# A change to a kernel

A Trainium2 kernel in Tile for eight cores. Each change is traced through the code before it is run; then its result is given, and at the end why.

## The inputs

From the reference program:

~~~python
kernel_name = 'mk_vit_tower_d1_tok_img1024_r4_361add'
~~~

The reference program's inputs, by name, type and shape, before any split over the cores:

~~~text
x: bfloat16 [16, 1, 1024, 256]
L0_tok_W1: bfloat16 [256, 128]
L0_tok_b1: bfloat16 [128]
L0_tok_W2: bfloat16 [128, 1]
L0_tok_b2: bfloat16 [1]
L0_attn_W_k: bfloat16 [256, 256]
L0_attn_W_v: bfloat16 [256, 256]
L0_attn_W_q: bfloat16 [256, 256]
L0_ffn_W1: bfloat16 [8, 1024, 256]
L0_ffn_b1: bfloat16 [8, 1024]
L0_ffn_W2: bfloat16 [8, 256, 1024]
L0_ffn_b2: bfloat16 [8, 256]
~~~

## The kernel

This version passes the check below.

~~~python
import concourse.bass as bass
import concourse.tile as tile
from concourse import mybir
from concourse.libnrt import PhysicalAddress, get_dma_mask_from_physical, logical_to_physical_core_id
from concourse.masks import make_identity
F32 = mybir.dt.float32
BF = mybir.dt.bfloat16
AF = mybir.ActivationFunctionType
OP = mybir.AluOpType
ET = mybir.EngineType
T = 16
D = 256
NH = 16
HW = 1024
def input_shard_spec():
    c = ("core_a", "core_b", "hbm")
    return {
        "x": (None, None, c, None),
        "L0_ffn_W1": (c, None, None),
        "L0_ffn_b1": (c, None),
        "L0_ffn_W2": (c, None, None),
        "L0_ffn_b2": (c, None),
    }
def kernel(tc, ins, outs):
    nc = tc.nc
    x = ins["x"]
    out = outs[0]
    PE, ACT, DVE, POOL = nc.tensor, nc.scalar, nc.vector, nc.gpsimd
    BATCHES = [(0, 3), (3, 6), (6, 9), (9, 11), (11, 12), (12, 13), (13, 14), (14, 15), (15, 16)]
    GROUPS = [(0, 2), (2, 4), (4, 6), (6, 8), (8, 10), (10, 12), (12, 14), (14, 15), (15, 16)]
    from contextlib import ExitStack
    with ExitStack() as es:
        es.enter_context(nc.allow_low_precision(reason="bf16 state and activations"))
        cp = es.enter_context(tc.sbuf_pool(name="const", bufs=1))
        sp = es.enter_context(tc.sbuf_pool(name="state", bufs=2))
        wp = es.enter_context(tc.sbuf_pool(name="work", bufs=2))
        xs = cp.tile([128, T, D], BF, name="xs")
        xv = x[:, 0, :, :].rearrange("t b d -> b t d")
        wn = cp.tile([128, 3, 2, D], BF, name="wn")
        w1 = cp.tile([128, 8, D], BF, name="w1")
        w2 = cp.tile([128, 2, 1024], BF, name="w2")
        b1 = cp.tile([128, 8], BF, name="b1")
        b2 = cp.tile([1, D], BF, name="b2")
        def ldx(eng, i):
            eng.dma_start(out=xs[:, 4 * i:4 * i + 4, :], in_=xv[:, 4 * i:4 * i + 4, :])
        def ldw(eng, i):
            nm = ("L0_attn_W_k", "L0_attn_W_q", "L0_attn_W_v")[i]
            eng.dma_start(out=wn[:, i], in_=ins[nm][:, :].rearrange("(c p) d -> p c d", p=128))
        ident = cp.tile([128, 128], BF, name="ident")
        nident = cp.tile([128, 128], BF, name="nident")
        eps = cp.tile([128, 1], F32, name="eps")
        sel = cp.tile([128, 128], BF, name="sel")
        mhalf = cp.tile([128, 4], F32, name="mhalf")
        scr = cp.tile([128, 1], F32, name="scr")
        wT = cp.tile([128, 2, 3 * D], BF, name="wT")
        xnT = cp.tile([128, 2, T * 128], BF, name="xnT")
        qs = cp.tile([128, T, D], BF, name="qs")
        kn = cp.tile([128, T, D], BF, name="kn")
        mg = cp.tile([128, 3 * D], BF, name="mg")
        mall = cp.tile([128, 8, 3 * D], BF, name="mall")
        ybuf = cp.tile([128, T, D], BF, name="ybuf")
        recv = cp.tile([128, 7, T, D], BF, name="recv")
        hbuf = cp.tile([128, T, D], BF, name="hbuf")
        st = cp.tile([128, T, 6], F32, name="st")
        mv = cp.tile([128, T, 2], F32, name="mv")
        rs = cp.tile([128, T], F32, name="rs")
        ks = cp.tile([128, T, 32], F32, name="ks")
        st2 = cp.tile([128, T, 6], F32, name="st2")
        mv2 = cp.tile([128, T, 2], F32, name="mv2")
        ve2 = cp.tile([128, T], F32, name="ve2")
        rs2 = cp.tile([128, T], F32, name="rs2")
        nb2 = cp.tile([128, T], F32, name="nb2")
        w2T = cp.tile([128, 8, D], BF, name="w2T")
        kb = cp.tile([128, T, D], BF, name="kb")
        kr = cp.tile([128, T, 32], BF, name="kr")
        cs = cp.tile([1, D], F32, name="cs")
        chi = cp.tile([1, D], F32, name="chi")
        clo = cp.tile([1, D], BF, name="clo")
        groups = [list(range(8))]
        es.enter_context(tc.manual_schedule(engines={ET.PE, ET.Activation, ET.DVE, ET.Pool}))
        for i in range(2):
            nc.sync.dma_start(out=xs[:, 2 * i:2 * i + 2, :], in_=xv[:, 2 * i:2 * i + 2, :])
        ldw(nc.scalar, 0)
        ldx(nc.sync, 1)
        ldx(nc.scalar, 2)
        ldw(nc.sync, 2)
        ldx(nc.sync, 3)
        ldw(nc.sync, 1)
        nc.sync.dma_start(out=w2[:], in_=ins["L0_ffn_W2"][0].rearrange("(c p) o -> p c o", p=128))
        nc.sync.dma_start(out=w1[:], in_=ins["L0_ffn_W1"][0].rearrange("(c p) d -> p c d", p=128))
        nc.sync.dma_start(out=b1[:], in_=ins["L0_ffn_b1"][0].rearrange("(c p) -> p c", p=128))
        nc.sync.dma_start(out=b2[:], in_=ins["L0_ffn_b2"][:, :])
        DVE.memset(eps[:], 1e-5)
        ACT.activation(scr[:], eps[:], AF.Sqrt)
        make_identity(nc, ident[:])
        DVE.tensor_scalar(nident[:], ident[:], -1.0, None, OP.mult)
        POOL.memset(sel[:], 0.0)
        POOL.memset(sel[0:2, :], 1.0)
        POOL.memset(mhalf[:], -0.5)
        POOL.memset(mg[:, 2 * D:], 0.0)
        def recipk(b):
            kf = ks[:, 4 * b:4 * b + 4, :].rearrange("p t n -> p (t n)")
            DVE.tensor_scalar(kf, kf, 1e-6, None, OP.add)
            DVE.reciprocal(kr[:, 4 * b:4 * b + 4, :].rearrange("p t n -> p (t n)"), kf)
        def knmul(b):
            DVE.tensor_tensor(
                kn[:, 4 * b:4 * b + 4, :].rearrange("p t (c j n) -> p (t c) j n", c=2, j=8),
                kb[:, 4 * b:4 * b + 4, :].rearrange("p t (c j n) -> p (t c) j n", c=2, j=8),
                kr[:, 4 * b:4 * b + 4, :].rearrange("p t (c n) -> p (t c) n", c=2).unsqueeze(2).broadcast_to([128, 8, 8, NH]),
                OP.mult)
        with tc.psum_pool(name="ps0", bufs=2) as p0:
            def wtrans(m, eng):
                for kc in range(2):
                    pt = p0.tile([128, 2, 2, 128], BF, name="pt")
                    for c in range(2):
                        PE.transpose(pt[:, 0, c, :], wn[:, m, c, kc * 128:(kc + 1) * 128], ident[:])
                    o_ = wT[:, kc, m * D:(m + 1) * D].rearrange("p (c j n) -> p c j n", c=2, j=8)
                    i_ = pt[:, 0].rearrange("p c (n j) -> p c j n", j=8)
                    if eng is ACT:
                        ACT.copy(o_, i_)
                    else:
                        DVE.tensor_copy(o_, i_)
            POOLXN = (3, 5, 7, 9, 11)
            POOLSQ = (1, 2, 3, 4)
            pks = {}
            xns = {}
            sqs = {}
            def d1(u):
                for t in (2 * u, 2 * u + 1):
                    DVE.bn_stats(st[:, t, :], xs[:, t, :])
                for t in (2 * u, 2 * u + 1):
                    DVE.bn_aggr(mv[:, t, :], st[:, t, :])
                ACT.activation(rs[:, 2 * u:2 * u + 2], mv[:, 2 * u:2 * u + 2, 1], AF.Sqrt, bias=eps[:, 0:1])
            def d2(u):
                DVE.reciprocal(rs[:, 2 * u:2 * u + 2], rs[:, 2 * u:2 * u + 2])
                for t in (2 * u, 2 * u + 1):
                    xn = wp.tile([128, D], BF, name="xn", bufs=6)
                    if t in POOLXN:
                        xc = wp.tile([128, D], F32, name="xc")
                        POOL.tensor_tensor(xc[:], xs[:, t, :], mv[:, t, 0:1].broadcast_to([128, D]), OP.subtract)
                        POOL.tensor_tensor(xn[:], xc[:], rs[:, t:t + 1].broadcast_to([128, D]), OP.mult)
                    else:
                        DVE.tensor_scalar(xn[:], xs[:, t, :], mv[:, t, 0:1], rs[:, t:t + 1], OP.subtract, OP.mult)
                    xns[t] = xn
            def x1(u):
                t0 = 2 * u
                pt = p0.tile([128, 2, 2, 128], BF, name="pt")
                for i in range(2):
                    for kc in range(2):
                        PE.transpose(pt[:, i, kc, :], xns[t0 + i][:, kc * 128:(kc + 1) * 128], ident[:])
                ACT.copy(xnT[:, :, t0 * 128:(t0 + 2) * 128].rearrange("p k (i b) -> p i k b", i=2), pt[:])
            def proj(u, m):
                pk = p0.tile([128, 2, D], F32, name="pk", bufs=3)
                for i in range(2):
                    t = 2 * u + i
                    for kc in range(2):
                        PE.matmul(pk[:, i, :], xnT[:, kc, t * 128:(t + 1) * 128], wT[:, kc, m * D:(m + 1) * D], start=kc == 0, stop=kc == 1)
                return pk
            def kcopy(u):
                ACT.copy(kb[:, 2 * u:2 * u + 2, :], pks[u][:])
            def sqr(u):
                sqs[u] = wp.tile([128, 2, D], BF, name="sq", bufs=4)
                kv = kb[:, 2 * u:2 * u + 2, :]
                (POOL if u in POOLSQ else DVE).tensor_tensor(sqs[u][:], kv, kv, OP.mult)
            def knorm(b):
                kp = p0.tile([128, 128], F32, name="kp", bufs=1)
                for i in range(2):
                    sv = sqs[2 * b + i][:].rearrange("p t (c j n) -> p j t c n", c=2, j=8)
                    for j in range(8):
                        PE.matmul(kp[:, i * 64:(i + 1) * 64].rearrange("p (t c n) -> p t c n", t=2, c=2), ident[:], sv[:, j], start=j == 0 and i == 0, stop=j == 7, skip_group_check=True)
                kf = ks[:, 4 * b:4 * b + 4, :].rearrange("p t n -> p (t n)")
                ACT.activation(kf, kp[:], AF.Sqrt)
            def m_trans(u):
                p = p0.tile([128, 2, 2, 128], BF, name="pt")
                for c in range(2):
                    for hc in range(2):
                        PE.transpose(p[:, c, hc, :], w2[:, hc, (2 * u + c) * 128:(2 * u + c + 1) * 128], ident[:])
                DVE.tensor_copy(w2T[:, 2 * u:2 * u + 2, :].rearrange("p c (h o) -> p c h o", h=2), p[:])
            warm = p0.tile([128, 512], F32, name="warm", bufs=1)
            for i in range(24):
                PE.matmul(warm[:, 0:128], ident[:], nident[:], start=True, stop=True, skip_group_check=True)
            d1(0)
            wtrans(0, ACT)
            d1(1)
            for u in range(8):
                d2(u)
                if u + 2 < 8:
                    d1(u + 2)
                x1(u)
                if u >= 1:
                    pks[u - 1] = proj(u - 1, 0)
                if u >= 2:
                    kcopy(u - 2)
                if u >= 3:
                    sqr(u - 3)
                if u == 5:
                    knorm(0)
                    wtrans(2, DVE)
                if u == 7:
                    knorm(1)
            pks[7] = proj(7, 0)
            sqr(5)
            wtrans(1, DVE)
            kcopy(6)
            recipk(0)
            kcopy(7)
            sqr(6)
            knorm(2)
            sqr(7)
            knmul(0)
            m_trans(0)
            knorm(3)
            q0 = proj(0, 1)
            DVE.tensor_copy(qs[:, 0:2, :], q0[:])
            m_trans(1)
            m_trans(2)
            m_trans(3)
        ACT.activation(scr[:], eps[:], AF.Silu)
        p1 = es.enter_context(tc.psum_pool(name="p1", bufs=1))
        S = [None, None]
        Q = {}
        dps = {}
        def bj(ap):
            return ap.rearrange("p (j n) -> p j n", j=8).unsqueeze(2).broadcast_to([128, 8, 8, NH])
        def v4(ap):
            return ap.rearrange("p (j i n) -> p j i n", j=8, i=8)
        def vproj(t):
            for h in range(2):
                d = p1.tile([128, 128], F32, name=f"dps{h}")
                for kc in range(2):
                    PE.matmul(d[:], xnT[:, kc, t * 128:(t + 1) * 128], wT[:, kc, 2 * D + h * 128:2 * D + (h + 1) * 128], start=kc == 0, stop=(kc == 1 and t == 0), skip_group_check=True)
                dps[t, h] = d
        qp = {}
        def qproj(u):
            p = p1.tile([128, 2, D], F32, name="qp")
            for i in range(2):
                t = 2 * u + i
                for kc in range(2):
                    PE.matmul(p[:, i, :], xnT[:, kc, t * 128:(t + 1) * 128], wT[:, kc, D:2 * D], start=kc == 0, stop=kc == 1)
            qp[u] = p
        def qcopy(u):
            ACT.copy(qs[:, 2 * u:2 * u + 2, :], qp[u][:])
        sqp = {}
        sls = {}
        def qred(t, h):
            if h == 0:
                sqp[t] = p1.tile([128, D], F32, name="sqp")
            for j in range(8):
                PE.matmul(sqp[t][:, h * 128:(h + 1) * 128], ident[:], Q[t, h][:, j * 128:(j + 1) * 128], start=(h == 0 and j == 0), stop=j == 7, skip_group_check=True)
        def silu(t):
            sl = wp.tile([128, D], BF, name="sl")
            sc = wp.tile([128, D], BF, name="sc")
            src = sqp[t][:].rearrange("p (c i n) -> p c i n", c=2, i=8)
            ACT.activation(sl[:].rearrange("p (c n i) -> p c i n", c=2, i=8), src, AF.Silu)
            ACT.copy(sc[:].rearrange("p (c n i) -> p c i n", c=2, i=8), src)
            sls[t] = (sl, sc)
        os_ = {}
        def post_o(t):
            os_[t] = wp.tile([128, D], BF, name="o")
            DVE.tensor_tensor(os_[t][:], sls[t][0][:], sls[t][1][:], OP.mult)
        def post_h(t):
            DVE.tensor_tensor(hbuf[:, t, :], os_[t][:], xs[:, t, :], OP.add)
        def post_s(t):
            DVE.bn_stats(st2[:, t, :], hbuf[:, t, :])
        def post_a(t):
            DVE.bn_aggr(mv2[:, t, :], st2[:, t, :])
        def group_of(t):
            for (a, b) in GROUPS:
                if a <= t < b:
                    return a, b
        def post_v(t):
            a, b = group_of(t)
            if t == b - 1:
                DVE.tensor_scalar(ve2[:, a:b], mv2[:, a:b, 1], 1e-5, None, OP.add)
                power(a, b)
        def post_n(t):
            a, b = group_of(t)
            if t == a:
                DVE.scalar_tensor_tensor(nb2[:, a:b], mv2[:, a:b, 0], -1.0, rs2[:, a:b], OP.mult, OP.mult)
        def power(a, b):
            POOL.tensor_tensor(rs2[:, a:b], ve2[:, a:b], mhalf[:, 0:b - a], OP.pow)
        hns = {}
        pts = {}
        hTs = {}
        zs = {}
        def hnorm(t, eng):
            hn = wp.tile([128, D], BF, name="hn")
            if eng is DVE:
                DVE.tensor_scalar(hn[:], hbuf[:, t, :], mv2[:, t, 0:1], rs2[:, t:t + 1], OP.subtract, OP.mult)
            else:
                ACT.activation(hn[:], hbuf[:, t, :], AF.Identity, bias=nb2[:, t:t + 1], scale=rs2[:, t:t + 1])
            hns[t] = hn
        def htrans(t):
            pt = p1.tile([128, 4, 2, 128], BF, name="pt")
            for kc in range(2):
                PE.transpose(pt[:, 0, kc, :], hns[t][:, kc * 128:(kc + 1) * 128], ident[:])
            pts[t] = pt
        def hcopy(t):
            hT = wp.tile([128, 2, 128], BF, name="hT")
            ACT.copy(hT[:], pts[t][:, 0])
            hTs[t] = hT
        def zmm(t):
            g = t // 2
            z = p1.tile([128, 512], F32, name="z")[:, 0:D]
            PE.matmul(z, ident[:], hbuf[:, t, :], start=True, stop=False)
            PE.matmul(z, sel[:], mall[:, g, 2 * D:], start=False, stop=False)
            for kc in range(2):
                PE.matmul(z, hTs[t][:, kc, :], mall[:, g, kc * D:(kc + 1) * D], start=False, stop=kc == 1)
            zs[t] = z
        def ycopy(t):
            ACT.copy(ybuf[:, t, :], zs[t])
        P = {}
        U = {}
        dd = {}
        A = {}
        def mulP(t, h):
            P[h] = wp.tile([128, HW], BF, name=f"P{h}", bufs=1)
            for c in range(2):
                r = slice(c * 512, (c + 1) * 512)
                k = kn[:, t, h * 128 + c * 64:h * 128 + (c + 1) * 64].rearrange("p (j n) -> p j n", j=4).unsqueeze(2).broadcast_to([128, 4, 8, NH])
                DVE.tensor_tensor(P[h][:, r].rearrange("p (j i n) -> p j i n", j=4, i=8), S[h][:, r].rearrange("p (j i n) -> p j i n", j=4, i=8), k, OP.mult)
        def red(t, h):
            for j in range(8):
                PE.matmul(dps[t, h][:], nident[:], P[h][:, j * 128:(j + 1) * 128], start=False, stop=j == 7, skip_group_check=True)
        def delta(t, h):
            dd[h] = wp.tile([128, 128], BF, name=f"d{h}")
            ACT.copy(dd[h][:], dps[t, h][:])
        def mulU(t, h):
            U[h] = wp.tile([128, HW], BF, name=f"U{h}")
            DVE.tensor_tensor(
                v4(U[h][:]), dd[h][:].rearrange("p (i n) -> p i n", i=8).unsqueeze(1).broadcast_to([128, 8, 8, NH]),
                bj(kn[:, t, h * 128:(h + 1) * 128]), OP.mult)
        def addS():
            for c in range(2):
                A[0, c] = p1.tile([128, 512], F32, name=f"A{c}")
                PE.matmul(A[0, c][:], ident[:], S[0][:, c * 512:(c + 1) * 512], start=True, stop=False)
        def addU():
            for c in range(2):
                PE.matmul(A[0, c][:], ident[:], U[0][:, c * 512:(c + 1) * 512], start=False, stop=True)
        def addV():
            A[1] = wp.tile([128, HW], BF, name="A1")
            DVE.tensor_tensor(A[1][:], S[1][:], U[1][:], OP.add)
        def tanh(t, h):
            Sn = sp.tile([128, HW], BF, name=f"S{h}", bufs=3)
            if t == 0:
                ACT.activation(Sn[:], U[h][:], AF.Tanh)
            elif h == 0:
                for c in range(2):
                    ACT.activation(Sn[:, c * 512:(c + 1) * 512], A[0, c][:], AF.Tanh)
            else:
                for c in range(2):
                    ACT.activation(Sn[:, c * 512:(c + 1) * 512], A[1][:, c * 512:(c + 1) * 512], AF.Tanh)
            S[h] = Ss[t, h] = Sn
        Ss = {}
        def mulQ(t, h, eng):
            Q[t, h] = wp.tile([128, HW], BF, name=f"Q{h}", bufs=3)
            eng.tensor_tensor(v4(Q[t, h][:]), v4(Ss[t, h][:]), bj(qs[:, t, h * 128:(h + 1) * 128]), OP.mult)
        def m_mm(hc):
            p = p1.tile([128, 512], F32, name=f"A{hc}")
            for c in range(8):
                PE.matmul(p[:, 0:D], w1[:, c, hc * 128:(hc + 1) * 128], w2T[:, c, :], start=c == 0, stop=c == 7)
            ACT.copy(mg[:, hc * D:(hc + 1) * D], p[:, 0:D])
        pb = {}
        def m_bias():
            pb[0] = p1.tile([128, 512], F32, name="z")
            for c in range(8):
                PE.matmul(pb[0][0:1, 0:D], b1[:, c:c + 1], w2T[:, c, :], start=c == 0, stop=c == 7)
        def m_bias2():
            DVE.tensor_tensor(cs[:], pb[0][0:1, 0:D], b2[:], OP.add)
            DVE.tensor_copy(mg[0:1, 2 * D:], cs[:])
            DVE.tensor_copy(chi[:], mg[0:1, 2 * D:])
            DVE.tensor_tensor(clo[:], cs[:], chi[:], OP.subtract)
            nc.sync.dma_start(out=mg[1:2, 2 * D:], in_=clo[:])
        with tc.collective(replica_groups=groups, shared_outs=[mall[:], recv[:]], sems=1 + len(BATCHES)) as cc:
            def m_send():
                cc.remote_dma_broadcast_einops(mall[:], mg[:], remote_sem=cc.sems[0], repeat="R p f -> S p R f")
                cc.wait_inc(cc.sems[0], 16, acquire=[mall[:]])
            def send(bi):
                t0, t1 = BATCHES[bi]
                sem = cc.sems[1 + bi]
                for arm in tc.SwitchCoreId([ET.Pool, ET.SP], n=256):
                    rank = arm.logical % 8
                    node = arm.node_id_4
                    base = arm.logical - rank
                    phys = [logical_to_physical_core_id(base + r, node) for r in range(8)]
                    if rank != 0:
                        dst = PhysicalAddress.from_phys(phys[0])
                        cc.remote_dma(
                            recv[:, rank - 1, t0:t1, :], ybuf[:, t0:t1, :], remote_sem=sem,
                            pid=dst.pnc, routing_id=dst.rid,
                            dma_engine_mask=get_dma_mask_from_physical(phys[rank], phys[0]))
                    else:
                        inc = sum(bin(get_dma_mask_from_physical(phys[r], phys[0])).count("1") for r in range(1, 8))
                        cc.wait_inc(sem, inc, acquire=[recv[:, :, t0:t1, :]])
                        ov = out[t0:t1].rearrange("t b d -> b t d")
                        nc.sync.dma_start(out=ov[0:128], in_=ybuf[:, t0:t1, :])
                        for t in range(t0, t1):
                            nc.sync.dma_start(out=out[t, 128:].rearrange("(r p) d -> p r d", p=128), in_=recv[:, :, t, :])
            done = [0]
            QDVE = (9,)
            def do_y(u):
                ycopy(u)
                if u == BATCHES[done[0]][1] - 1:
                    send(done[0])
                    done[0] += 1
            vproj(0)
            for t in range(T):
                last = t == T - 1
                hn_t, hc_t, y_t = t - 5, t - 6, t - 6
                if t > 0:
                    mulP(t, 0)
                    red(t, 0)
                if t >= 3:
                    post_a(t - 3)
                if hn_t >= 0:
                    post_n(hn_t)
                if hc_t >= 0:
                    htrans(hc_t)
                if t > 0:
                    mulP(t, 1)
                    red(t, 1)
                    addS()
                if t >= 3:
                    post_v(t - 3)
                if t >= 2:
                    silu(t - 2)
                delta(t, 0)
                if hc_t >= 0:
                    hcopy(hc_t)
                if hn_t >= 0:
                    hnorm(hn_t, ACT)
                if 1 <= t <= 7:
                    qcopy(t)
                delta(t, 1)
                if y_t >= 1:
                    do_y(y_t - 1)
                if t >= 2:
                    post_o(t - 2)
                mulU(t, 0)
                if t >= 2:
                    post_h(t - 2)
                mulU(t, 1)
                if t > 0:
                    addU()
                    addV()
                if t - 1 in QDVE:
                    mulQ(t - 1, 1, DVE)
                if t >= 2:
                    post_s(t - 2)
                if t in (0, 2, 4):
                    recipk(t // 2 + 1)
                if t in (1, 3, 5):
                    knmul(t // 2 + 1)
                tanh(t, 0)
                tanh(t, 1)
                if t == 0:
                    m_mm(0)
                    m_mm(1)
                    m_bias()
                if t == 1:
                    m_bias2()
                mulQ(t, 0, DVE if last else POOL)
                if t not in QDVE:
                    mulQ(t, 1, DVE if last else POOL)
                if hc_t >= 0:
                    zmm(hc_t)
                if t + 1 < T:
                    vproj(t + 1)
                if t <= 6:
                    qproj(t + 1)
                if t == 1:
                    m_send()
                if t >= 1:
                    qred(t - 1, 0)
                    qred(t - 1, 1)
            htrans(10)
            post_a(13)
            post_v(13)
            hnorm(11, DVE)
            silu(14)
            do_y(9)
            hcopy(10)
            zmm(10)
            htrans(11)
            post_o(14)
            post_h(14)
            qred(15, 0)
            qred(15, 1)
            post_s(14)
            do_y(10)
            hcopy(11)
            zmm(11)
            post_a(14)
            silu(15)
            post_v(14)
            hnorm(12, DVE)
            htrans(12)
            post_o(15)
            post_h(15)
            hnorm(13, DVE)
            post_s(15)
            hcopy(12)
            do_y(11)
            post_a(15)
            zmm(12)
            post_v(15)
            htrans(13)
            hnorm(14, DVE)
            hcopy(13)
            do_y(12)
            zmm(13)
            htrans(14)
            hnorm(15, DVE)
            hcopy(14)
            do_y(13)
            zmm(14)
            htrans(15)
            hcopy(15)
            do_y(14)
            zmm(15)
            do_y(15)
~~~

## The check

Each version is built for the chip and then run in the instruction-level simulator with its race detector on. The run must end, and the outputs must be finite and agree with the reference within bounds. A version can fail by a data race, a semaphore race, a deadlock, NaN or inf, wrong values, a read of memory that it has not written, or a refusal by the build. The simulator fills memory that was never written with NaN and refuses most reads of bytes that still belong to an earlier tile. Tile gives a tile its slot at its first write; tiles of one tag take their slots in the order in which the code first writes them, while other ready work may be reordered; a deadlock over slots is found when the kernel is built. The race detector takes semaphore waits and drains, with what follows from them, as order. Queue order serves between TensorE's matmuls and transposes, except in the row-tile case below; on another engine it does not order a compute instruction's write after an earlier compute instruction's read, whatever the distance. It also counts as data races, when nothing orders them, two engines on one PSUM bank and 32-partition quadrant, reads included; two matmuls from different row tiles of one tiling mode into one bank and quadrant; and two Pool instructions in which different Q7 cores both read or both write the same 16 partitions, the cores being counted from each operand's start partition. A wait on an engine's compute instruction covers its earlier compute instructions. Most reads of SBUF or PSUM bytes last written under another tensor's name are refused, padding included.

## Change 1, to the kernel above

~~~diff
--- before.py
+++ after.py
@@ -53,7 +53,13 @@
         mhalf = cp.tile([128, 4], F32, name="mhalf")
         scr = cp.tile([128, 1], F32, name="scr")
         wT = cp.tile([128, 2, 3 * D], BF, name="wT")
+        xT = cp.tile([128, 2, T * 128], BF, name="xT")
         xnT = cp.tile([128, 2, T * 128], BF, name="xnT")
+        cdiag = cp.tile([128, 128], BF, name="cdiag")
+        coff = cp.tile([128, 128], BF, name="coff")
+        dg = cp.tile([128, T, 128], BF, name="dg")
+        sd = cp.tile([128, T], F32, name="sd")
+        wr = cp.tile([128, 2, 3 * D], BF, name="wr")
         qs = cp.tile([128, T, D], BF, name="qs")
         kn = cp.tile([128, T, D], BF, name="kn")
         mg = cp.tile([128, 3 * D], BF, name="mg")
@@ -73,16 +79,14 @@
         w2T = cp.tile([128, 8, D], BF, name="w2T")
         kb = cp.tile([128, T, D], BF, name="kb")
         kr = cp.tile([128, T, 32], BF, name="kr")
-        cs = cp.tile([1, D], F32, name="cs")
-        chi = cp.tile([1, D], F32, name="chi")
         clo = cp.tile([1, D], BF, name="clo")
         groups = [list(range(8))]
         es.enter_context(tc.manual_schedule(engines={ET.PE, ET.Activation, ET.DVE, ET.Pool}))
         for i in range(2):
             nc.sync.dma_start(out=xs[:, 2 * i:2 * i + 2, :], in_=xv[:, 2 * i:2 * i + 2, :])
         ldw(nc.scalar, 0)
-        ldx(nc.sync, 1)
-        ldx(nc.scalar, 2)
+        ldx(nc.scalar, 1)
+        ldx(nc.sync, 2)
         ldw(nc.sync, 2)
         ldx(nc.sync, 3)
         ldw(nc.sync, 1)
@@ -94,13 +98,15 @@
         ACT.activation(scr[:], eps[:], AF.Sqrt)
         make_identity(nc, ident[:])
         DVE.tensor_scalar(nident[:], ident[:], -1.0, None, OP.mult)
+        POOL.memset(coff[:], -1.0 / D)
+        DVE.tensor_tensor(cdiag[:], ident[:], coff[:], OP.add)
         POOL.memset(sel[:], 0.0)
         POOL.memset(sel[0:2, :], 1.0)
         POOL.memset(mhalf[:], -0.5)
         POOL.memset(mg[:, 2 * D:], 0.0)
         def recipk(b):
             kf = ks[:, 4 * b:4 * b + 4, :].rearrange("p t n -> p (t n)")
-            DVE.tensor_scalar(kf, kf, 1e-6, None, OP.add)
+            DVE.scalar_tensor_tensor(ks[:, 4 * b:4 * b + 4, :], sd[:, 4 * b:4 * b + 4].unsqueeze(2).broadcast_to([128, 4, 32]), 1e-6, ks[:, 4 * b:4 * b + 4, :], OP.mult, OP.add)
             DVE.reciprocal(kr[:, 4 * b:4 * b + 4, :].rearrange("p t n -> p (t n)"), kf)
         def knmul(b):
             DVE.tensor_tensor(
@@ -108,113 +114,173 @@
                 kb[:, 4 * b:4 * b + 4, :].rearrange("p t (c j n) -> p (t c) j n", c=2, j=8),
                 kr[:, 4 * b:4 * b + 4, :].rearrange("p t (c n) -> p (t c) n", c=2).unsqueeze(2).broadcast_to([128, 8, 8, NH]),
                 OP.mult)
+        def diag(t, eng):
+            if eng is POOL:
+                POOL.tensor_tensor(dg[:, t, :], ident[:], rs[:, t:t + 1].broadcast_to([128, 128]), OP.mult)
+            else:
+                DVE.tensor_scalar(dg[:, t, :], ident[:], rs[:, t:t + 1], None, OP.mult)
+        def strans(u, pt):
+            for i in range(2):
+                t = 2 * u + i
+                for kc in range(2):
+                    PE.matmul(pt[:, i, kc, :], xs[:, t, kc * 128:(kc + 1) * 128], dg[:, t, :], start=(i == 0 and kc == 0), stop=True, skip_group_check=True)
+        def scopy(u, pt, eng):
+            o_ = xnT[:, :, 2 * u * 128:(2 * u + 2) * 128].rearrange("p k (i b) -> p i k b", i=2)
+            (ACT.copy if eng is ACT else DVE.tensor_copy)(o_, pt)
         with tc.psum_pool(name="ps0", bufs=2) as p0:
-            def wtrans(m, eng):
+            POOLSQ = (0, 1, 3, 4, 6)
+            ACTSQ = (2, 5)
+            pks = {}
+            sqs = {}
+            wps = {}
+            def wtr(m):
+                wps[m] = p0.tile([128, 2, 2, 128], BF, name="pt", bufs=3)
                 for kc in range(2):
-                    pt = p0.tile([128, 2, 2, 128], BF, name="pt")
                     for c in range(2):
-                        PE.transpose(pt[:, 0, c, :], wn[:, m, c, kc * 128:(kc + 1) * 128], ident[:])
-                    o_ = wT[:, kc, m * D:(m + 1) * D].rearrange("p (c j n) -> p c j n", c=2, j=8)
-                    i_ = pt[:, 0].rearrange("p c (n j) -> p c j n", j=8)
-                    if eng is ACT:
-                        ACT.copy(o_, i_)
-                    else:
-                        DVE.tensor_copy(o_, i_)
-            POOLXN = (3, 5, 7, 9, 11)
-            POOLSQ = (1, 2, 3, 4)
-            pks = {}
-            xns = {}
-            sqs = {}
-            def d1(u):
+                        PE.transpose(wps[m][:, kc, c, :], wn[:, m, c, kc * 128:(kc + 1) * 128], ident[:])
+            def wcp(m, kc, eng):
+                o_ = wr[:, kc, m * D:(m + 1) * D].rearrange("p (c j n) -> p c j n", c=2, j=8)
+                i_ = wps[m][:, kc].rearrange("p c (n j) -> p c j n", j=8)
+                (ACT.copy if eng is ACT else DVE.tensor_copy)(o_, i_)
+            def wcen(m):
+                p = p0.tile([128, 2, D], F32, name="pk", bufs=4)
+                for kc in range(2):
+                    for k2 in range(2):
+                        PE.matmul(p[:, kc, :], (cdiag if k2 == kc else coff)[:], wr[:, k2, m * D:(m + 1) * D], start=k2 == 0, stop=k2 == 1)
+                ACT.copy(wT[:, :, m * D:(m + 1) * D], p[:])
+            def stats(u):
                 for t in (2 * u, 2 * u + 1):
                     DVE.bn_stats(st[:, t, :], xs[:, t, :])
+            def aggr(u):
                 for t in (2 * u, 2 * u + 1):
                     DVE.bn_aggr(mv[:, t, :], st[:, t, :])
-                ACT.activation(rs[:, 2 * u:2 * u + 2], mv[:, 2 * u:2 * u + 2, 1], AF.Sqrt, bias=eps[:, 0:1])
-            def d2(u):
-                DVE.reciprocal(rs[:, 2 * u:2 * u + 2], rs[:, 2 * u:2 * u + 2])
-                for t in (2 * u, 2 * u + 1):
-                    xn = wp.tile([128, D], BF, name="xn", bufs=6)
-                    if t in POOLXN:
-                        xc = wp.tile([128, D], F32, name="xc")
-                        POOL.tensor_tensor(xc[:], xs[:, t, :], mv[:, t, 0:1].broadcast_to([128, D]), OP.subtract)
-                        POOL.tensor_tensor(xn[:], xc[:], rs[:, t:t + 1].broadcast_to([128, D]), OP.mult)
-                    else:
-                        DVE.tensor_scalar(xn[:], xs[:, t, :], mv[:, t, 0:1], rs[:, t:t + 1], OP.subtract, OP.mult)
-                    xns[t] = xn
-            def x1(u):
-                t0 = 2 * u
-                pt = p0.tile([128, 2, 2, 128], BF, name="pt")
+            def stdv(b):
+                ACT.activation(sd[:, 4 * b:4 * b + 4], mv[:, 4 * b:4 * b + 4, 1], AF.Sqrt, bias=eps[:, 0:1])
+            pts0 = {}
+            def xtr(u):
+                pts0[u] = p0.tile([128, 2, 2, 128], BF, name="pt", bufs=3)
                 for i in range(2):
                     for kc in range(2):
-                        PE.transpose(pt[:, i, kc, :], xns[t0 + i][:, kc * 128:(kc + 1) * 128], ident[:])
-                ACT.copy(xnT[:, :, t0 * 128:(t0 + 2) * 128].rearrange("p k (i b) -> p i k b", i=2), pt[:])
-            def proj(u, m):
-                pk = p0.tile([128, 2, D], F32, name="pk", bufs=3)
+                        PE.transpose(pts0[u][:, i, kc, :], xs[:, 2 * u + i, kc * 128:(kc + 1) * 128], ident[:])
+            def xcp(u, eng):
+                o_ = xT[:, :, 2 * u * 128:(2 * u + 2) * 128].rearrange("p k (i b) -> p i k b", i=2)
+                (ACT.copy if eng is ACT else DVE.tensor_copy)(o_, pts0[u][:])
+            def kproj(u):
+                pk = p0.tile([128, 2, D], F32, name="pk", bufs=4)
                 for i in range(2):
                     t = 2 * u + i
                     for kc in range(2):
-                        PE.matmul(pk[:, i, :], xnT[:, kc, t * 128:(t + 1) * 128], wT[:, kc, m * D:(m + 1) * D], start=kc == 0, stop=kc == 1)
-                return pk
+                        PE.matmul(pk[:, i, :], xT[:, kc, t * 128:(t + 1) * 128], wT[:, kc, 0:D], start=kc == 0, stop=kc == 1)
+                pks[u] = pk
             def kcopy(u):
                 ACT.copy(kb[:, 2 * u:2 * u + 2, :], pks[u][:])
-            def sqr(u):
                 sqs[u] = wp.tile([128, 2, D], BF, name="sq", bufs=4)
                 kv = kb[:, 2 * u:2 * u + 2, :]
-                (POOL if u in POOLSQ else DVE).tensor_tensor(sqs[u][:], kv, kv, OP.mult)
-            def knorm(b):
+                if u in ACTSQ:
+                    ACT.activation(sqs[u][:], pks[u][:], AF.Square)
+                else:
+                    (POOL if u in POOLSQ else DVE).tensor_tensor(sqs[u][:], kv, kv, OP.mult)
+            kps = {}
+            def kred(b):
                 kp = p0.tile([128, 128], F32, name="kp", bufs=1)
                 for i in range(2):
                     sv = sqs[2 * b + i][:].rearrange("p t (c j n) -> p j t c n", c=2, j=8)
                     for j in range(8):
                         PE.matmul(kp[:, i * 64:(i + 1) * 64].rearrange("p (t c n) -> p t c n", t=2, c=2), ident[:], sv[:, j], start=j == 0 and i == 0, stop=j == 7, skip_group_check=True)
-                kf = ks[:, 4 * b:4 * b + 4, :].rearrange("p t n -> p (t n)")
-                ACT.activation(kf, kp[:], AF.Sqrt)
-            def m_trans(u):
-                p = p0.tile([128, 2, 2, 128], BF, name="pt")
-                for c in range(2):
-                    for hc in range(2):
-                        PE.transpose(p[:, c, hc, :], w2[:, hc, (2 * u + c) * 128:(2 * u + c + 1) * 128], ident[:])
-                DVE.tensor_copy(w2T[:, 2 * u:2 * u + 2, :].rearrange("p c (h o) -> p c h o", h=2), p[:])
-            warm = p0.tile([128, 512], F32, name="warm", bufs=1)
-            for i in range(24):
-                PE.matmul(warm[:, 0:128], ident[:], nident[:], start=True, stop=True, skip_group_check=True)
-            d1(0)
-            wtrans(0, ACT)
-            d1(1)
-            for u in range(8):
-                d2(u)
-                if u + 2 < 8:
-                    d1(u + 2)
-                x1(u)
-                if u >= 1:
-                    pks[u - 1] = proj(u - 1, 0)
-                if u >= 2:
-                    kcopy(u - 2)
-                if u >= 3:
-                    sqr(u - 3)
-                if u == 5:
-                    knorm(0)
-                    wtrans(2, DVE)
-                if u == 7:
-                    knorm(1)
-            pks[7] = proj(7, 0)
-            sqr(5)
-            wtrans(1, DVE)
+                kps[b] = kp
+            def ksqrt(b):
+                ACT.activation(ks[:, 4 * b:4 * b + 4, :].rearrange("p t n -> p (t n)"), kps[b][:], AF.Sqrt)
+            warm = p0.tile([128, 512], F32, name="kp", bufs=1)
+            def fill(n):
+                for i in range(n):
+                    PE.matmul(warm[:, 0:128], ident[:], nident[:], start=True, stop=True, skip_group_check=True)
+            fill(14)
+            xtr(0)
+            stats(0)
+            xcp(0, DVE)
+            wtr(0)
+            wcp(0, 0, ACT)
+            wcp(0, 1, DVE)
+            xtr(1)
+            fill(2)
+            xcp(1, DVE)
+            wcen(0)
+            aggr(0)
+            stats(1)
+            xtr(2)
+            kproj(0)
+            kcopy(0)
+            xcp(2, DVE)
+            aggr(1)
+            xtr(3)
+            kproj(1)
+            kcopy(1)
+            xcp(3, DVE)
+            stdv(0)
+            stats(2)
+            xtr(4)
+            kproj(2)
+            kcopy(2)
+            xcp(4, DVE)
+            wtr(2)
+            stats(3)
+            xtr(5)
+            kproj(3)
+            kcopy(3)
+            wcp(2, 0, ACT)
+            wcp(2, 1, ACT)
+            xcp(5, DVE)
+            aggr(2)
+            aggr(3)
+            xtr(6)
+            kproj(4)
+            kcopy(4)
+            stdv(1)
+            wcen(2)
+            xcp(6, DVE)
+            stats(4)
+            xtr(7)
+            kproj(5)
+            kcopy(5)
+            kred(0)
+            wtr(1)
+            xcp(7, DVE)
+            stats(5)
+            ksqrt(0)
+            kproj(6)
             kcopy(6)
+            aggr(4)
+            aggr(5)
+            kproj(7)
+            kcopy(7)
+            kred(1)
+            ksqrt(1)
+            stdv(2)
+            stats(6)
+            stats(7)
+            aggr(6)
+            aggr(7)
+            wcp(1, 0, ACT)
+            wcp(1, 1, ACT)
+            kred(2)
+            ksqrt(2)
+            wcen(1)
+            kred(3)
+            ksqrt(3)
+            stdv(3)
             recipk(0)
-            kcopy(7)
-            sqr(6)
-            knorm(2)
-            sqr(7)
+            DVE.reciprocal(rs[:, 0:8], sd[:, 0:8])
+            diag(0, DVE)
+            diag(1, DVE)
+            pt = p0.tile([128, 2, D], F32, name="pk", bufs=4)[:].rearrange("p i (k b) -> p i k b", k=2)
+            strans(0, pt)
+            scopy(0, pt, DVE)
             knmul(0)
-            m_trans(0)
-            knorm(3)
-            q0 = proj(0, 1)
-            DVE.tensor_copy(qs[:, 0:2, :], q0[:])
-            m_trans(1)
-            m_trans(2)
-            m_trans(3)
+            for t in range(2, 8):
+                diag(t, POOL)
+            DVE.reciprocal(rs[:, 8:16], sd[:, 8:16])
+            for t in range(8, 12):
+                diag(t, POOL)
         ACT.activation(scr[:], eps[:], AF.Silu)
         p1 = es.enter_context(tc.psum_pool(name="p1", bufs=1))
         S = [None, None]
@@ -355,21 +421,33 @@
         def mulQ(t, h, eng):
             Q[t, h] = wp.tile([128, HW], BF, name=f"Q{h}", bufs=3)
             eng.tensor_tensor(v4(Q[t, h][:]), v4(Ss[t, h][:]), bj(qs[:, t, h * 128:(h + 1) * 128]), OP.mult)
-        def m_mm(hc):
-            p = p1.tile([128, 512], F32, name=f"A{hc}")
+        mp = {}
+        def m_trans(u):
+            p = p1.tile([128, 512], BF, name="z")[:].rearrange("p (c h i) -> p c h i", c=2, h=2)
+            for c in range(2):
+                for hc in range(2):
+                    PE.transpose(p[:, c, hc, :], w2[:, hc, (2 * u + c) * 128:(2 * u + c + 1) * 128], ident[:])
+            mp[u] = p
+        def m_tcopy(u):
+            ACT.copy(w2T[:, 2 * u:2 * u + 2, :].rearrange("p c (h o) -> p c h o", h=2), mp[u])
+        def m_mm(hc, half):
+            if half == 0:
+                mp["m"] = p1.tile([128, 512], F32, name="z")
+            for c in range(4 * half, 4 * half + 4):
+                PE.matmul(mp["m"][:, 0:D], w1[:, c, hc * 128:(hc + 1) * 128], w2T[:, c, :], start=c == 0, stop=c == 7)
+        def m_copy(hc):
+            ACT.copy(mg[:, hc * D:(hc + 1) * D], mp["m"][:, 0:D])
+        def m_bias():
+            mp["b"] = p1.tile([128, 512], F32, name="z")
             for c in range(8):
-                PE.matmul(p[:, 0:D], w1[:, c, hc * 128:(hc + 1) * 128], w2T[:, c, :], start=c == 0, stop=c == 7)
-            ACT.copy(mg[:, hc * D:(hc + 1) * D], p[:, 0:D])
-        pb = {}
-        def m_bias():
-            pb[0] = p1.tile([128, 512], F32, name="z")
-            for c in range(8):
-                PE.matmul(pb[0][0:1, 0:D], b1[:, c:c + 1], w2T[:, c, :], start=c == 0, stop=c == 7)
-        def m_bias2():
-            DVE.tensor_tensor(cs[:], pb[0][0:1, 0:D], b2[:], OP.add)
-            DVE.tensor_copy(mg[0:1, 2 * D:], cs[:])
-            DVE.tensor_copy(chi[:], mg[0:1, 2 * D:])
-            DVE.tensor_tensor(clo[:], cs[:], chi[:], OP.subtract)
+                PE.matmul(mp["b"][0:1, 0:D], b1[:, c:c + 1], w2T[:, c, :], start=c == 0, stop=False)
+            PE.matmul(mp["b"][0:1, 0:D], ident[0:1, 0:1], b2[:], start=False, stop=False)
+        def m_bhi():
+            ACT.copy(mg[0:1, 2 * D:], mp["b"][0:1, 0:D])
+        def m_blo():
+            PE.matmul(mp["b"][0:1, 0:D], nident[0:1, 0:1], mg[0:1, 2 * D:], start=False, stop=True)
+        def m_blc():
+            ACT.copy(clo[:], mp["b"][0:1, 0:D])
             nc.sync.dma_start(out=mg[1:2, 2 * D:], in_=clo[:])
         with tc.collective(replica_groups=groups, shared_outs=[mall[:], recv[:]], sems=1 + len(BATCHES)) as cc:
             def m_send():
@@ -403,7 +481,31 @@
                 if u == BATCHES[done[0]][1] - 1:
                     send(done[0])
                     done[0] += 1
+            def m_all(f, *a):
+                return lambda: f(*a)
+            def pair(u):
+                p = p1.tile([128, 2, D], F32, name="qp")[:].rearrange("p i (k b) -> p i k b", k=2)
+                strans(u, p)
+                scopy(u, p, ACT)
+            EARLY_ACT = {
+                1: [m_all(m_tcopy, 1)],
+                2: [m_all(m_tcopy, 2)],
+                3: [m_all(m_tcopy, 3)],
+                4: [m_all(m_copy, 0)],
+                5: [m_all(m_copy, 1)],
+                6: [m_all(m_bhi), m_all(m_blo), m_all(m_blc)],
+            }
+            EARLY_PE = {
+                0: [m_all(m_trans, 0), m_all(m_tcopy, 0), m_all(m_trans, 1)],
+                1: [m_all(m_trans, 2)],
+                2: [m_all(m_trans, 3)],
+                3: [m_all(m_mm, 0, 0), m_all(m_mm, 0, 1)],
+                4: [m_all(m_mm, 1, 0), m_all(m_mm, 1, 1)],
+                5: [m_all(m_bias)],
+            }
             vproj(0)
+            qproj(0)
+            qcopy(0)
             for t in range(T):
                 last = t == T - 1
                 hn_t, hc_t, y_t = t - 5, t - 6, t - 6
@@ -431,6 +533,9 @@
                     hnorm(hn_t, ACT)
                 if 1 <= t <= 7:
                     qcopy(t)
+                if t in EARLY_ACT:
+                    for f in EARLY_ACT[t]:
+                        f()
                 delta(t, 1)
                 if y_t >= 1:
                     do_y(y_t - 1)
@@ -453,12 +558,13 @@
                     knmul(t // 2 + 1)
                 tanh(t, 0)
                 tanh(t, 1)
-                if t == 0:
-                    m_mm(0)
-                    m_mm(1)
-                    m_bias()
+                if t <= 6:
+                    pair(t + 1)
+                for f in EARLY_PE.get(t, ()):
+                    f()
                 if t == 1:
-                    m_bias2()
+                    for t_ in range(12, 16):
+                        diag(t_, POOL)
                 mulQ(t, 0, DVE if last else POOL)
                 if t not in QDVE:
                     mulQ(t, 1, DVE if last else POOL)
@@ -468,7 +574,7 @@
                     vproj(t + 1)
                 if t <= 6:
                     qproj(t + 1)
-                if t == 1:
+                if t == 6:
                     m_send()
                 if t >= 1:
                     qred(t - 1, 0)
~~~

### Trace

1. The diff in order.
 - Const pool: adds `xT`, `cdiag`, `coff`, `dg`, `sd`, `wr`; drops `cs`, `chi`.
 - Loads: `ldx` 1 and 2 swap queues.
 - Setup: `coff` and `cdiag` are filled.
 - `recipk` adds `sd*1e-6`; `diag`, `strans`, `scopy` are new.
 - p0 phase is rewritten: tags `pt` (3), `pk` (4), `kp` (1, shared with `warm`).
 - `m_*` functions move to p1 tag `z`; the bias low part comes from PE.
 - `pair`, `EARLY_ACT`, `EARLY_PE`, `qproj(0)` and `qcopy(0)` are added. `pair` uses tag `qp`.
 - Loop: the old `m_mm` calls at t == 0 go, the remaining `diag` calls run at t == 1, and `m_send()` moves from t == 1 to t == 6.

2. SBUF growth. `xT` 8192 + `cdiag` 256 + `coff` 256 + `dg` 4096 + `sd` 64 + `wr` 3072 is about 15.9 KB, less 2 KB for `cs`, `chi`, and less the work tags `xn` (6 × 512) and `xc` (2 × 1024). Net growth is near 9 KB. The large residents are `recv` 57344, `mall` 12288, and seven tiles of 8192 (`xs`, `xnT`, `xT`, `qs`, `kn`, `ybuf`, `hbuf`) plus `kb` at 8192: about 135 KB. The weights and `wT`, `wr`, `w2T`, `dg`, `mg` add about 25 KB. Work and state tags (P 4 KB, U 8 KB, Q 12 KB, S 12 KB, A1 4 KB, smaller ones about 10 KB) add about 50 KB. That is about 210,000 bytes against roughly 208 KiB, which is 212,992, so a more careful sum follows.

3. Sum in bytes. Const: eight at 8192 = 65536; `recv` 57344; `mall` 12288; `wn` 3072; `w1` 4096; `w2` 4096; `b2` 512; `ident`, `nident`, `sel`, `cdiag`, `coff` 1280; `wT` 3072; `wr` 3072; `dg` 4096; `mg` 1536; `w2T` 4096; `ks` 2048; `kr` 1024; `clo` 512; `st`, `st2` 768; small ones about 700. Total about 169,100. State: 2 × 3 × 2048 = 12288. Work: `sq` 4096, `sl`, `sc`, `o`, `hn`, `hT` 5 × 1024 = 5120, `P` 4096, `d` 1024, `U` 8192, `A1` 4096, `Q` 12288: 38,912. All together about 220,300 bytes. Step 2's estimate was low. The before version by the same count is near 211,500. Its work tags add `xn` 3072 and `xc` 2048, its const lacks 15.9 KB and has 2 KB more.

4. The sum against the limit. 224 KiB is 229,376 bytes, and the Trainium skill's SBUF page puts about 208 KiB, 212,992, usable after the SWDGE descriptor scratch. No printed line makes Pool issue a DMA by `dma_start`, and the builder's actual reservation is not printed. The total lies between the two figures, so space cannot be decided from these lines and remains a secondary risk.

5. PSUM in p0: 3 + 4 + 1 = 8 banks, and each tile is at most 2 KiB. Does a slot wait point forward? The `pt` order is xtr0, wtr0, xtr1, xtr2, xtr3, xtr4, wtr2, xtr5, xtr6, xtr7, wtr1. xtr2 needs `xcp(0, DVE)`, xtr3 needs both `wcp(0, ...)`, xtr7 needs both `wcp(2, ...)`, wtr1 needs `xcp(5, DVE)`; each stands earlier. `kp`: `warm` has no reader and ends with `fill(2)`; `kred(1)` follows `ksqrt(0)`, `kred(2)` follows `ksqrt(1)`, `kred(3)` follows `ksqrt(2)`. `pk`: every reader precedes the fourth later tile. No cycle.

6. Arithmetic. `strans` gives out[d, b] = x[b, d]·rs[b]. Its flags are `start=(i == 0 and kc == 0)`; by the Trainium skill's PSUM page that start clears the bank's bits, and the other three blocks overwrite disjoint columns. `wcen` multiplies by I − 1/256; 255/256 and −1/256 are exact in bf16, so the mean is removed through the weights. K is left unscaled, and k'/(‖k'‖ + 1e-6·sd) equals the old quotient. `stdv(b)` follows the four aggregates it reads in each of b = 0..3. The values hold.

7. `diag` before `strans`: dg 2–11 are written by Pool before p1 opens, 12–15 at t = 1. `pair(1)` at t = 0 reads 2 and 3; `pair(5)` at t = 4 reads 10 and 11; `pair(6)` at t = 5 reads 12 and 13. Every one is written first.

8. p1 tags: `dps0`, `dps1`, `qp`, `sqp`, `pt`, `z`, `A0`, `A1` make eight banks. `qp`: qproj(0), qcopy(0), pair(1) with `scopy`, qproj(1), qcopy(1) at t = 1, pair(2), and so to qproj(7) at t = 6 and qcopy(7) at t = 7. Each reader comes before the next first write.

9. `z`: m_trans(0), tcopy(0), m_trans(1); tcopy(1) at t = 1 then m_trans(2); tcopy(3) at t = 3 then `m_mm(0, ·)`; `m_copy(0)` at t = 4; `m_copy(1)` at t = 5 then `m_bias`; t = 6 runs bhi, blo, blc. The next `z` tile is zmm(0) at t = 6, after blc. The bias residual uses K = 1 matmuls with start False onto set bits, so it is sum − hi. This closes.

10. `mall`: who writes it before the first read? Its only writer is `cc.remote_dma_broadcast_einops(mall[:], mg[:], ...)` in `m_send`, with `cc.wait_inc(cc.sems[0], 16, acquire=[mall[:]])`. Its reader is `zmm`: `PE.matmul(z, sel[:], mall[:, g, 2 * D:], ...)` and two more with `mall[:, g, kc * D:...]`. In the loop `hc_t = t - 6`. At t = 5 it is −1 and no zmm runs. At t = 6 it is 0.

11. Does `m_send` precede zmm(0) within trip 6? The body reads `if hc_t >= 0: zmm(hc_t)`, then `vproj(t + 1)`, then `qproj(t + 1)`, then `if t == 6: m_send()`. The reader is issued first. Before the change, `m_send` ran at t = 1, five trips ahead of it.

12. Can anything else order them? The engines follow the order in which the code is written, and dependencies are drawn from earlier accesses; at zmm(0) `mall` has no earlier write and no acquire. No memset of `mall` is printed, and `shared_outs=[mall[:], recv[:]]` names the buffers. So zmm(0) streams `mall[:, 0, ...]` while it still holds the NaN fill. The remote writes of other cores could also arrive unordered with this read, which is a possible race, but only a second consequence of the same placement.

13. Forecast. Slots, flags and scale algebra close; the space total is open. The certain fault is at t = 6: three matmuls read `mall` before the broadcast that first writes it. Against the core's own broadcast it holds on every core and every schedule that keeps PE order. It should be met as a read of never-written memory; if only its value were noticed, NaN would travel through `z` into `ybuf`.

Verdict before the run: it reads memory that it has not written, or goes out of bounds (chance of passing: 4 in 100).

### Result

The version was refused by the build.

~~~text
ValueError: Not enough space for pool "work" with 38 kb per partition, max_allocated=0 in MemoryType.SB. There was 30.65625 kb per partition left
Pool allocated at kernel.py:47
~~~

## Trying a fix

The message says that pool "work" needs 38 kb, 38,912 bytes, and that 30.65625 kb, 31,392 bytes, is left: 7,520 too few. Step 3 counted the 38,912, and step 4 left space open. The const additions set it off: `xT` 8,192, `dg` 4,096, `wr` 3,072 and small tiles, less 2,048 for `cs` and `chi`. A repair has to free 7,520 bytes. `xT` alone suffices: its last reader is `kproj(7)`, while `hbuf`, equally large, is first written by `post_h(0)` at t == 2. A view of `hbuf` keeps one tensor name, and Tile orders the reuse. Steps 10 and 11 also hold: `zmm(0)` reads `mall` before `m_send()` is issued at t == 6. The send therefore moves before `zmm`, after `m_blc` has queued the last write of `mg`.

~~~diff
--- before.py
+++ after.py
@@ -54,5 +54,4 @@
         scr = cp.tile([128, 1], F32, name="scr")
         wT = cp.tile([128, 2, 3 * D], BF, name="wT")
-        xT = cp.tile([128, 2, T * 128], BF, name="xT")
         xnT = cp.tile([128, 2, T * 128], BF, name="xnT")
         cdiag = cp.tile([128, 128], BF, name="cdiag")
@@ -68,4 +67,5 @@
         recv = cp.tile([128, 7, T, D], BF, name="recv")
         hbuf = cp.tile([128, T, D], BF, name="hbuf")
+        xT = hbuf[:].rearrange("p (k t) d -> p k (t d)", k=2)
         st = cp.tile([128, T, 6], F32, name="st")
         mv = cp.tile([128, T, 2], F32, name="mv")
@@ -569,4 +569,6 @@
                 if t not in QDVE:
                     mulQ(t, 1, DVE if last else POOL)
+                if t == 6:
+                    m_send()
                 if hc_t >= 0:
                     zmm(hc_t)
@@ -575,6 +577,4 @@
                 if t <= 6:
                     qproj(t + 1)
-                if t == 6:
-                    m_send()
                 if t >= 1:
                     qred(t - 1, 0)
~~~

The view returns 8,192 bytes, so 39,584 are left for 38,912, a margin of 672. The send precedes the first `mall` read, and nothing it needs waits for `zmm(0)`. The four `sq` slots close: `kred(0)` does not depend on `sqs[4]` or `sqs[5]`. What remains open is whether the check accepts `m_bhi` reading the bias group before its `stop`, and the K = 1 matmuls beside K = 128 ones in that bank. Chance of passing: 66 in 100.

The patched version stopped with an error in the simulator.

~~~text
concourse.bass_interp.WorkerFailure: Worker process crashed during simulation: 1 (exit code 1), 2 (exit code 1), 3 (exit code 1), 4 (exit code 1), 5 (exit code 1), 6 (exit code 1), 7 (exit code 1), 8 (exit code 1)
Worker 1 raised RuntimeError: Attempt to read from psum tensor z_1004 but that data is in the middle of an accumulation group.
(The other workers' errors are in this exception's `raised`, and on stderr.)
~~~

### A second try, on top of the first

The first fault is gone: the pools fit and the simulator ran. The new message names PSUM tensor `z_1004`, read inside an accumulation group. Among the printed users of tag `z`, only the bias tile is read before a `stop`. At t == 5, `m_bias` issues eight matmuls and the `b2` one, all with `stop=False`. At t == 6, `m_bhi` copies that row to `mg`, while the only `stop=True` comes later, in `m_blo`. The change's `stop=False` lines in `m_bias` brought this about; step 9 followed only slots and values. This repair closes the group before `m_bhi` reads, yet still forms the sum minus its high part. Continuing a closed group would lean on `skip_group_check`, so `m_blo` instead rebuilds the same nine products in a fresh group and closes it after `nident`.

~~~diff
--- before.py
+++ after.py
@@ -438,12 +438,15 @@
         def m_copy(hc):
             ACT.copy(mg[:, hc * D:(hc + 1) * D], mp["m"][:, 0:D])
+        def m_bsum(fin):
+            for c in range(8):
+                PE.matmul(mp["b"][0:1, 0:D], b1[:, c:c + 1], w2T[:, c, :], start=c == 0, stop=False)
+            PE.matmul(mp["b"][0:1, 0:D], ident[0:1, 0:1], b2[:], start=False, stop=fin)
         def m_bias():
             mp["b"] = p1.tile([128, 512], F32, name="z")
-            for c in range(8):
-                PE.matmul(mp["b"][0:1, 0:D], b1[:, c:c + 1], w2T[:, c, :], start=c == 0, stop=False)
-            PE.matmul(mp["b"][0:1, 0:D], ident[0:1, 0:1], b2[:], start=False, stop=False)
+            m_bsum(True)
         def m_bhi():
             ACT.copy(mg[0:1, 2 * D:], mp["b"][0:1, 0:D])
         def m_blo():
+            m_bsum(False)
             PE.matmul(mp["b"][0:1, 0:D], nident[0:1, 0:1], mg[0:1, 2 * D:], start=False, stop=True)
         def m_blc():
~~~

`m_bhi` now reads a closed group. The new group in the same tile starts with `start=True` after that read, repeats the same order of sums, and ends before `m_blc`, so the residual is unchanged and no slot or SBUF byte is added. Every other PSUM copy follows a `stop`. Open risks are the K = 1 matmuls beside the K = 128 ones, and a race or a value error in the part that the crash kept from running. Chance of passing: 77 in 100.

The patched version passed the check.

The run confirms that the space, the `mall` order and the bias group pass together. It does not test the `m_send` hunk alone, and the patched version was not run on a chip. The patch cures the refusal with the change kept, and reuses `hbuf`'s bytes. It gives up one continuous bias group: `m_blo` repeats nine matmuls. That hunk serves the check, since the Trainium skill's PSUM page allows a synchronised read in mid-group.

## Why change 1 failed

The builder's capacity check decides: const, state and work together must fit one partition. The SBUF page of the Trainium skill gives about 208 KiB (212,992 bytes) usable after the descriptor scratch. The printed tiles of the passing kernel take 211,584, and the change grows the total by 8,768. The message puts the changed version 7,520 bytes short, so the passing kernel had 1,248 free, which protected it. These figures put the builder's limit at 212,832, which is 160 bytes under 212,992.

The second fault's rule is the simulator's: a PSUM read must not fall inside an open accumulation group. The old `m_bias` closed its group at c == 7, before `m_bias2` read it.

On a chip. The build refuses this version, so no program exists and nothing reaches a chip.

The trace in hindsight. Step 4 went wrong. Step 3 had the right total, "about 220,300 bytes", but step 4 declared that "space cannot be decided" because "No printed line makes Pool issue a DMA". It assumed that the scratch might not be reserved, though the skill's figure of about 208 KiB states the carveout without that condition. Step 3's count of the passing kernel, near 211,500, fitted just under that limit and left no room for about 9 KB. Step 13 carried the error on with "the space total is open", and the verdict forecast a read of unwritten memory, while the build refuses the version before anything can run.

Step 9 followed slots and values and said "This closes". It did not ask whether the group was closed when `m_bhi` read it; the first try's run showed that it was not.

The fault of steps 10 to 12 stands in the code, but no run met it: the refusal came first, and both tries already had the send moved. In the patched version `m_send()` runs at t == 6 before `zmm(hc_t)`.

To carry over. When a change adds const tiles to a kernel already near the roughly 208 KiB per partition that the Trainium skill gives as usable, add every pool in bytes and hold the total against that figure, before looking for faults that need a built program. For the simulator, also check that each PSUM read comes after its group's `stop`; a chip allows a synchronised read before it.
